# Last layer: normalise and store the first 56 node blocks while the final twelve chunks are still being processed

A Trainium2 kernel in raw Bass, reviewed for correctness before it was run.

## The reference

~~~python
import numpy as np
import jax
import jax.numpy as jnp
def _softmax(x, axis=-1):
    return jax.nn.softmax(x, axis=axis)
def _gelu(x):
    return jax.nn.gelu(x, approximate=True)
def _silu(x):
    return jax.nn.silu(x)
def _sigmoid(x):
    return jax.nn.sigmoid(x)
def _layernorm(x, axis=-1, eps=1e-05):
    m = jnp.mean(x, axis=axis, keepdims=True)
    v = jnp.var(x, axis=axis, keepdims=True)
    return (x - m) / jnp.sqrt(v + eps)
def _scatter_add(tgt, idx, src, axis=0):
    return tgt.at[idx].add(src)
def _segment_sum(src, seg, n):
    return jax.ops.segment_sum(src, seg, n)
kernel_name = 'mk_gnn_resnorm_d4_gnn_r8_646488'
def setup_inputs(seed: int=0):
    np.random.seed(seed)
    _w = jnp.asarray
    def _rec_inputs():
        import jax
        import jax.numpy as jnp
        _gk = jax.random.key(seed)
        x = -0.0005207 + 1.001 * jax.random.normal(jax.random.fold_in(_gk, 1), (8192, 32), jnp.float32)
        src = jax.random.randint(jax.random.fold_in(_gk, 2), (262144,), 0, 8192, jnp.int32)
        dst = jax.random.randint(jax.random.fold_in(_gk, 3), (262144,), 0, 8192, jnp.int32)
        _o = jnp.argsort(dst, stable=True)
        src = src[_o]
        dst = dst[_o]
        edge_attr_32 = 0.000216709 + 1.00012 * jax.random.normal(jax.random.fold_in(_gk, 12), (262144, 32), jnp.float32)
        edge_attr_4 = 0.000714719 + 1.00021 * jax.random.normal(jax.random.fold_in(_gk, 13), (262144, 4), jnp.float32)
        edge_type_64 = jax.random.randint(jax.random.fold_in(_gk, 15), (262144,), 0, 64, jnp.int32)
        edge_weight = 0.000452788 + 0.999756 * jax.random.normal(jax.random.fold_in(_gk, 16), (262144,), jnp.float32)
        return (x, src, dst, edge_attr_32, edge_attr_4, edge_type_64, edge_weight)
    x, src, dst, edge_attr_32, edge_attr_4, edge_type_64, edge_weight = _rec_inputs()
    def _L0_gnn_setup():
        import jax, jax.numpy as jnp
        import numpy as np
        N_NODES = 8192
        N_EDGES = 32768
        IN_FEAT = 32
        OUT_FEAT = 32
        NUM_RELS = 64
        key = jax.random.key(seed)
        k1, k2, k3, k4, k5 = jax.random.split(key, 5)
        feat = jax.random.normal(k1, (N_NODES, IN_FEAT), dtype=jnp.float32)
        weight = jax.random.normal(k2, (NUM_RELS, IN_FEAT, OUT_FEAT), dtype=jnp.float32)
        src = jax.random.randint(k3, (N_EDGES,), 0, N_NODES, dtype=jnp.int32)
        dst = jax.random.randint(k4, (N_EDGES,), 0, N_NODES, dtype=jnp.int32)
        etypes = jax.random.randint(k5, (N_EDGES,), 0, NUM_RELS, dtype=jnp.int32)
        return {'feat': feat, 'weight': weight, 'src': src, 'dst': dst, 'etypes': etypes}
    _L0_gnn_all = _L0_gnn_setup()
    _L0_gnn_in = {k: v for k, v in _L0_gnn_all.items() if k in ('weight',)}
    del _L0_gnn_all
    def _L1_gnn_setup():
        import jax, jax.numpy as jnp
        import numpy as np
        N_NODES = 12500
        N_EDGES = 200000
        D_FEAT = 32
        key = jax.random.key(seed)
        k1, k2, k3 = jax.random.split(key, 3)
        x = jax.random.normal(k1, (N_NODES, D_FEAT), dtype=jnp.float32)
        a = jax.random.randint(k2, (2, N_EDGES), 0, N_NODES, dtype=jnp.int64)
        e = jax.random.normal(k3, (N_EDGES,), dtype=jnp.float32)
        return {'x': x, 'a': a, 'e': e}
    _L1_gnn_all = _L1_gnn_setup()
    _L1_gnn_in = {k: v for k, v in _L1_gnn_all.items() if k in ()}
    del _L1_gnn_all
    def _L2_gnn_setup():
        import jax, jax.numpy as jnp
        import numpy as np
        N_NODES = 12500
        N_EDGES = 200000
        D_FEAT = 32
        key = jax.random.key(seed)
        kx, ke = jax.random.split(key)
        x = jax.random.normal(kx, (N_NODES, D_FEAT), dtype=jnp.float32)
        edge_index = jax.random.randint(ke, (2, N_EDGES), 0, N_NODES, dtype=jnp.int64)
        return {'x': x, 'edge_index': edge_index}
    _L2_gnn_all = _L2_gnn_setup()
    _L2_gnn_in = {k: v for k, v in _L2_gnn_all.items() if k in ()}
    del _L2_gnn_all
    def _L3_gnn_setup():
        import jax, jax.numpy as jnp
        import numpy as np
        MUL = 8
        N_NODES = 12500
        N_EDGES = 100000
        EDGE_DIM = 32
        MLP_DIM = 64
        W_NUMEL = 4 * MUL * MUL
        ALPHA = 0.25
        C110 = 1.0 / np.sqrt(3.0)
        SI_SCALE = 1.0 / np.sqrt(MUL)
        key = jax.random.key(seed)
        ks = jax.random.split(key, 10)
        node_attr = jax.random.normal(ks[0], (N_NODES, 4 * MUL), dtype=jnp.float32)
        edge_index = jax.random.randint(ks[1], (2, N_EDGES), 0, N_NODES, dtype=jnp.int64)
        edge_sh = jax.random.normal(ks[2], (N_EDGES, 4), dtype=jnp.float32)
        edge_feat = jax.random.normal(ks[3], (N_EDGES, EDGE_DIM), dtype=jnp.float32)
        W1 = jax.random.normal(ks[4], (EDGE_DIM, MLP_DIM), dtype=jnp.float32) / np.sqrt(EDGE_DIM)
        b1 = jnp.zeros((MLP_DIM,), dtype=jnp.float32)
        W2 = jax.random.normal(ks[5], (MLP_DIM, W_NUMEL), dtype=jnp.float32) / np.sqrt(MLP_DIM)
        b2 = jnp.zeros((W_NUMEL,), dtype=jnp.float32)
        si_w0 = jax.random.normal(ks[6], (MUL, MUL), dtype=jnp.float32)
        si_w1 = jax.random.normal(ks[7], (MUL, MUL), dtype=jnp.float32)
        return {'node_attr': node_attr, 'edge_index': edge_index, 'edge_sh': edge_sh, 'edge_feat': edge_feat, 'W1': W1, 'b1': b1, 'W2': W2, 'b2': b2, 'si_w0': si_w0, 'si_w1': si_w1}
    _L3_gnn_all = _L3_gnn_setup()
    _L3_gnn_in = {k: v for k, v in _L3_gnn_all.items() if k in ('W1', 'b1', 'W2', 'b2', 'si_w0', 'si_w1')}
    del _L3_gnn_all
    return {'x': x, 'src': src, 'dst': dst, 'edge_attr_32': edge_attr_32, 'edge_attr_4': edge_attr_4, 'edge_type_64': edge_type_64, 'edge_weight': edge_weight, 'L0_gnn_weight': _L0_gnn_in['weight'], 'L3_gnn_W1': _L3_gnn_in['W1'], 'L3_gnn_b1': _L3_gnn_in['b1'], 'L3_gnn_W2': _L3_gnn_in['W2'], 'L3_gnn_b2': _L3_gnn_in['b2'], 'L3_gnn_si_w0': _L3_gnn_in['si_w0'], 'L3_gnn_si_w1': _L3_gnn_in['si_w1']}
def reference(x, src, dst, edge_attr_32, edge_attr_4, edge_type_64, edge_weight, L0_gnn_weight, L3_gnn_W1, L3_gnn_b1, L3_gnn_W2, L3_gnn_b2, L3_gnn_si_w0, L3_gnn_si_w1):
    import jax
    import jax.numpy as jnp
    def _L0_gnn_ref(feat, weight, src, dst, etypes):
        import jax, jax.numpy as jnp
        import numpy as np
        N_NODES = 8192
        N_EDGES = 32768
        IN_FEAT = 32
        OUT_FEAT = 32
        NUM_RELS = 64
        w_e = jnp.take(weight, etypes, axis=0)
        h_src = jnp.take(feat, src, axis=0)
        msg = jnp.einsum('ei,eio->eo', h_src, w_e)
        out = jax.ops.segment_sum(msg, dst, num_segments=N_NODES)
        return out
    def _L1_gnn_ref(x, a, e):
        import jax, jax.numpy as jnp
        import numpy as np
        N_NODES = 12500
        N_EDGES = 200000
        D_FEAT = 32
        src = a[0]
        tgt = a[1]
        msgs = x[src] * e[:, None]
        out = jax.ops.segment_sum(msgs, tgt, num_segments=x.shape[0])
        return out
    def _L2_gnn_ref(x, edge_index):
        import jax, jax.numpy as jnp
        import numpy as np
        N_NODES = 12500
        N_EDGES = 200000
        D_FEAT = 32
        src = edge_index[0]
        dst = edge_index[1]
        msgs = jnp.take(x, src, axis=0)
        out = jax.ops.segment_sum(msgs, dst, num_segments=x.shape[0])
        return out
    def _L3_gnn_ref(node_attr, edge_index, edge_sh, edge_feat, W1, b1, W2, b2, si_w0, si_w1):
        import jax, jax.numpy as jnp
        import numpy as np
        MUL = 8
        N_NODES = 12500
        N_EDGES = 100000
        EDGE_DIM = 32
        MLP_DIM = 64
        W_NUMEL = 4 * MUL * MUL
        ALPHA = 0.25
        C110 = 1.0 / np.sqrt(3.0)
        SI_SCALE = 1.0 / np.sqrt(MUL)
        n = node_attr.shape[0]
        e = edge_sh.shape[0]
        h = jax.nn.relu(edge_feat @ W1 + b1)
        w = (h @ W2 + b2).reshape(e, 4, MUL, MUL)
        w_000, w_011, w_101, w_110 = (w[:, 0], w[:, 1], w[:, 2], w[:, 3])
        s = node_attr[:, :MUL]
        v = node_attr[:, MUL:].reshape(n, MUL, 3)
        src, dst = (edge_index[0], edge_index[1])
        s_e = s[src]
        v_e = v[src]
        sh0 = edge_sh[:, 0]
        sh1 = edge_sh[:, 1:4]
        m0 = ALPHA * (jnp.einsum('ei,eio->eo', s_e * sh0[:, None], w_000) + C110 * jnp.einsum('eim,em,eio->eo', v_e, sh1, w_110))
        m1 = ALPHA * (jnp.einsum('ei,em,eio->eom', s_e, sh1, w_011) + jnp.einsum('eim,eio->eom', v_e * sh0[:, None, None], w_101))
        out0 = jax.ops.segment_sum(m0, dst, num_segments=n)
        out1 = jax.ops.segment_sum(m1.reshape(e, MUL * 3), dst, num_segments=n).reshape(n, MUL, 3)
        out0 = out0 + SI_SCALE * (s @ si_w0)
        out1 = out1 + SI_SCALE * jnp.einsum('nim,io->nom', v, si_w1)
        return jnp.concatenate([out0, out1.reshape(n, MUL * 3)], axis=-1)
    edge_index = jnp.stack([src, dst])
    x = _layernorm(x + _L0_gnn_ref(x, L0_gnn_weight, src, dst, edge_type_64), axis=-1)
    x = _layernorm(x + _L1_gnn_ref(x, edge_index, edge_weight), axis=-1)
    x = _layernorm(x + _L2_gnn_ref(x, edge_index), axis=-1)
    x = _layernorm(x + _L3_gnn_ref(x, edge_index, edge_attr_4, edge_attr_32, L3_gnn_W1, L3_gnn_b1, L3_gnn_W2, L3_gnn_b2, L3_gnn_si_w0, L3_gnn_si_w1), axis=-1)
    return x
_drawn_inputs = setup_inputs
def setup_inputs(seed=0):
    import zlib
    import numpy as np
    out = dict(_drawn_inputs(seed))
    spreads = {'L3_gnn_b1': (0.0, 0.1), 'L3_gnn_b2': (0.0, 0.1)}
    factors = {}
    for name, (base, spread) in spreads.items():
        noise = np.random.default_rng([zlib.crc32(name.encode()), seed]).standard_normal(out[name].shape)
        drawn = base * np.exp(spread * noise) if base else spread * noise
        out[name] = jnp.asarray(drawn.astype(out[name].dtype))
    for name, factor in factors.items():
        out[name] = (out[name] * factor).astype(out[name].dtype)
    return out
~~~

## The kernel before

This version passed the check below.

Parts that the change does not touch are left out, as marked.

~~~python
from contextlib import ExitStack
import concourse.bass as bass
from concourse import mybir
P = 128
F = 32
TILES = 16
CHUNK = TILES * P
SLOTS = 4
GROUP = 4
MUL = 8
HALF = 1024
SLOT = 64
LANES = 4
SAMPLE = 4
STEP = 32
BITS = 13
STRIP_D = 64
HALF_D = 16
GROUP_D = 4
GROUPS = 8
SUPER = 8
LOADS = 6
TRIO = 3
LATE = 32
WIDE = 16
LOADS_1 = 7
COUNT_HI = 16
COUNT_SETS = 16
COUNT_IN = 3
REPEATS = 4
AHEAD = 12
AHEAD_HI = 2
AHEAD_PARTS = 5
ALU = mybir.AluOpType
ACT = mybir.ActivationFunctionType
F32 = mybir.dt.float32
I32 = mybir.dt.int32
BF16 = mybir.dt.bfloat16
F8 = mybir.dt.float8e4
U8 = mybir.dt.uint8
AX = mybir.AxisListType
ALPHA = 0.25
C110 = 3.0 ** -0.5
SI_SCALE = MUL ** -0.5
HID = 64
WN = 4 * MUL * MUL
A_END = 2 * MUL * MUL
Q_END = 3 * MUL * MUL
MA = MUL * MUL
MQ = MA + 3 * MUL
MSG = MQ + 3 * MUL * 4
ZC = 2 * MUL
SETUP_MINMAX = 8
SETUP_COL = 10
SETUP_ROW = 12
SETUP_BASE = 17
TABLE_GROUP = 4
def build(nc, x, src, dst, edge_attr_32, edge_attr_4, edge_type_64, edge_weight, L0_gnn_weight,
          L3_gnn_W1, L3_gnn_b1, L3_gnn_W2, L3_gnn_b2, L3_gnn_si_w0, L3_gnn_si_w1, out):
    NODES = x.shape[0]
    EDGES = src.shape[0]
    RELS = L0_gnn_weight.shape[0]
    BLOCKS = NODES // P
    CHUNKS = EDGES // CHUNK
    COLS = CHUNKS * TILES
    ROUNDS = CHUNKS // SLOTS
    KT = COLS // P
    HIS = NODES // P
    SUPERS = CHUNKS // SUPER
    SAMPLES = EDGES // P // SAMPLE
    STEPS = SAMPLES // STEP
    EARLY = CHUNKS - LATE
    PARTS = [(SUPER * k, SUPER) for k in range(7)] + [(56, 4), (60, 4)]
    SET_LIST = [(n, m) for n in range(len(PARTS)) for m in range(2 if n < AHEAD_PARTS else 0, CHUNKS // WIDE)]
    SETS = len(SET_LIST)
    LOAD_SETS = [i for i, (n, _) in enumerate(SET_LIST) for _ in range(PARTS[n][1] // 4)]
    AHEAD_STEPS, AHEAD_STD = 6 * (ROUNDS - AHEAD), 2 * (ROUNDS - AHEAD)
# ... lines 78 to 80 left out
    with ExitStack() as ctx:
        def sb(name, shape, dt=F32):
            return ctx.enter_context(nc.sbuf_tensor(name, shape, dt))
        def sem(name):
            return ctx.enter_context(nc.semaphore(name))
        rel_table = nc.dram_tensor("rel_table", [NODES * RELS, F], F32).ap()
        records = nc.dram_tensor("records", [EDGES + SLOT, 2], I32).ap()
        adj = nc.dram_tensor("adj", [CHUNKS, P, HIS, STRIP_D], F32).ap()
        counts = nc.dram_tensor("counts", [CHUNKS, P, HIS, STRIP_D], U8).ap()
        rows = [rel_table] + [nc.dram_tensor(f"x_rows_{n}", [NODES, F], F32).ap() for n in (1, 2, 3)]
        ARENA = 29696
# ... lines 92 to 173 left out
        assert taken[0] <= ARENA - 2 * TILES * P
        def half_part(h, at, width):
            a = half_at[h][:, at * HALF_D // 2:(at + width) * HALF_D // 2].bitcast(BF16)
            return a.rearrange("p (g c j) -> p g c j", g=HALF_D // LANES, j=LANES)
# ... lines 178 to 221 left out
        edge_in = cut(SLOTS * TILES * F).rearrange("p (s j f) -> p s j f", s=SLOTS, f=F)
        sh = sb("sh", [P, SLOTS, TILES, 4])
        edge_T = cut(GROUP * P)
        hidden = cut(2 * GROUP * GROUP * P).rearrange("p (s q n) -> p s q n", s=2, q=GROUP)[0:HID + 1]
        z = cut(2 * TILES * 5 * MUL).rearrange("p (s j f) -> p s j f", s=2, j=TILES)
        cprod = sb("cprod", [P, TILES, MUL, 3])
        prod_a = cut(GROUP * A_END).rearrange("p (j o i) -> p j o i", j=GROUP, o=MUL)
        prod_q = cut(GROUP * MUL * MUL).rearrange("p (j o i) -> p j o i", j=GROUP, o=MUL)
        prod_v = cut(GROUP * 3 * MUL * MUL).rearrange("p (j m o i) -> p j m o i", j=GROUP, m=3, o=MUL)
        q_sum = sb("q_sum", [P, GROUP, MUL])
        msg = cut(2 * TILES * MSG).rearrange("p (s j f) -> p s j f", s=2, j=TILES)
        folded = sb("folded", [P, F])
        folded_q = sb("folded_q", [P, 3 * MUL])
        HALF_BLOCKS = BLOCKS // 2
        LAST_SQ, LAST_STD = 2 * len(PARTS), AHEAD_STD + 2 * len(PARTS)
        x_parts = table_flat[:, 0:BLOCKS * 3 * F // 2].bitcast(BF16).rearrange("p (b k f) -> p b k f", b=BLOCKS, k=3)
        xn = sb("xn", [P, BLOCKS, F])
        acc = sb("acc", [P, BLOCKS + 2, F])
        x_lin = acc[:, 0:BLOCKS, :]
        cen = table_out[:, 0, :].rearrange("p (b f) -> p b f", f=F)
        sq = table_out[:, 1, :].rearrange("p (b f) -> p b f", f=F)
        st1 = sb("st1", [P, BLOCKS])
        st2 = sb("st2", [P, BLOCKS])
        st3 = sb("st3", [P, BLOCKS])
        psum = ctx.enter_context(nc.psum_tensor("psum", [P, 8, 512], F32))
        pair = [psum[:, 2 * k:2 * k + 2, :].rearrange("p a b -> p (a b)") for k in range(2)]
        bank_t = psum[:, 4, :]
        bank_h = [psum[:, 5, :], psum[:, 6, :]]
        bank_s = psum[:, 7, :]
        bank_slot = psum[:, 6, :]
        iota_bank = psum[:, 5, 0:P]
        loaded = sem("loaded")
        x_loaded = sem("x_loaded")
        rel_loaded = sem("rel_loaded")
        iota_done = sem("iota_done")
        setup = sem("setup")
        ident_done = sem("ident_done")
        turned = sem("turned")
        keys_ready = sem("keys_ready")
        meta_ready = sem("meta_ready")
        x_lin_in = sem("x_lin_in")
        x_staged = sem("x_staged")
        x_turned = sem("x_turned")
        xT_ready = sem("xT_ready")
        table_mm = sem("table_mm")
        copied = sem("copied")
        table_stored = [sem(f"table_stored_{n}") for n in range(4)]
        rows_in = [[sem(f"rows_in_{l}_{s}") for s in range(SLOTS)] for l in ("first", "middle")]
        rows_in.append(rows_in[1])
# ... lines 271 to 277 left out
        BEFORE = [0, 0, CHUNKS, 0]
# ... lines 279 to 322 left out
        strip_turned = [sem(f"strip_turned_{l}") for l in range(2)]
        zeroed = sem("zeroed")
        w3_loaded = sem("w3_loaded")
        w3_ready = sem("w3_ready")
        self_made = sem("self_made")
        self_added = sem("self_added")
        edges_in = [sem(f"edges_in_{s}") for s in range(SLOTS)]
        edges_turned = sem("edges_turned")
        edge_T_ready = sem("edge_T_ready")
        hidden_made = sem("hidden_made")
        hidden_ready = sem("hidden_ready")
        z_scaled = sem("z_scaled")
        z_free = sem("z_free")
        w_made = sem("w_made")
        pair_free = sem("pair_free")
        cprod_ready = sem("cprod_ready")
        c_ready = sem("c_ready")
        a_ready = sem("a_ready")
        pq_ready = sem("pq_ready")
        q_ready = sem("q_ready")
        half_a = sem("half_a")
        half_v = sem("half_v")
        folds = sem("folds")
        msg_ready = sem("msg_ready")
        folded_ready = sem("folded_ready")
        extra = {n: sem("extra_" + n) for n in ("window", "steps", "moved", "onehot", "scattered",
                                                 "fold", "folded", "added")}
        edge_cols = lambda a: a.rearrange("(c p j) -> p c j", p=P, j=TILES)
        node_rows = lambda a: a.rearrange("(b p) f -> p b f", p=P)
        cols3_of = lambda a: a.rearrange("p (c j) -> p c j", j=TILES)
        cols3 = lambda t: cols3_of(t[:, :])
        edge_rows = edge_attr_32.rearrange("(c p j) f -> c p (j f)", p=P, j=TILES)
        sh_rows = edge_attr_4.rearrange("(c p j) f -> c p (j f)", p=P, j=TILES)
        W3_LOADS = 16 * (4 * 5 + 3)
        def numbers_at(eng, ap, least, most):
            return nc.values_load_multi_w_load_instructions(
                ap, [eng.engine], min_val=least, max_val=most,
                skip_runtime_bounds_check_because="worked out on the chip within these bounds")[1]
        def blocks_of(eng, c):
            return numbers_at(eng, meta[0:1, bass.ds(c, 1), :].rearrange("a c k -> a (c k)"), 0, BLOCKS)
        def first_block_of(eng, c):
            return numbers_at(eng, meta[0:1, bass.ds(c, 1), 0:1].rearrange("a c k -> a (c k)"), 0, BLOCKS)[0]
        def is_dense(eng):
            eng.wait_ge(dense_known, 1)
            return numbers_at(eng, dense_ok[0:1, 0:1], 0, 1)[0]
        def is_regular(eng):
            eng.wait_ge(regular_known, 1)
            return numbers_at(eng, regular_ok[0:1, 0:1], 0, 1)[0]
        SLOT_LINKS, TAKE_LINKS = 11, 7
# ... lines 372 to 387 left out
        def _(sp):
# ... lines 389 to 396 left out
            sp.dma_start(cols3(key_i), edge_cols(edge_type_64)).then_inc(loaded, 16)
            sp.dma_start(xn[:, :, :], node_rows(x)).then_inc(x_loaded, 16)
            sp.wait_ge(packed, 3)
            sp.dma_start(records[0:EDGES, :].rearrange("(p e) w -> p e w", p=P), rec).then_inc(records_out, 16)
# ... lines 401 to 431 left out
            with sp.If(regular):
# ... lines 433 to 463 left out
                def load_counts(n):
                    i = n // 4
                    first, part_hi = 4 * SUPER * (i // 4) + SUPER * (n % 4), COUNT_HI * (i % 4)
                    sp.wait_ge(*((strip_used[1], i - COUNT_IN + 1) if i >= COUNT_IN else (strip_used[0], load_after(n))))
                    sp.dma_start(load_2[load_slot(n)].bitcast(U8).rearrange("p (s k) -> p s k", s=SUPER),
                                 counts[first:first + SUPER, :, part_hi:part_hi + COUNT_HI, :]
                                 .rearrange("s p h d -> p s (h d)")).then_inc(strip_in[1][i % COUNT_IN], 16)
                CHUNKS_IN = CHUNKS // SUPER
# ... lines 472 to 498 left out
        def _(pool):
# ... lines 500 to 515 left out
            def gather_chunk(l, s):
                pool.wait_ge(idx_in[s], pool.snap(due[s]))
                pool.reg_add(due[s], due[s], 16)
                for j in range(TILES):
                    pool.indirect_dma_start(
                        gathered[:, s, j, :], None, rows[l],
                        bass.IndirectOffsetOnAxis(ap=idx[:, s, j:j + 1], axis=0),
                    ).then_inc(group_in[s][j // GROUP] if l == 3 else rows_in[l][s], 16)
            def gather(l):
                if l >= 1:
                    pool.wait_ge(rows_out[l - 1], 16)
                with looped(pool, 0, ROUNDS):
                    for s in range(SLOTS):
# ... lines 529 to 546 left out
        def _(act):
# ... lines 548 to 565 left out
            for g in range(BLOCKS // TABLE_GROUP):
                for n in range(4):
                    table_copies(g, n)
                    table_store(g, n)
            def normalise(l, store=True):
                act.wait_ge(sq_done, 2 * l + 1)
                act.activation(sq[:, :, :], cen[:, :, :], ACT.Square).then_inc(sq_done, 1)
                act.wait_ge(std_done, 2 * l + 1)
                act.activation(st2[:, :], st1[:, :], ACT.Sqrt, bias=(epsc_out if l == 3 else epsc)[:, :], scale=1.0 / F
                               ).then_inc(std_done, 1)
                if store:
                    act.wait_ge(x_ready, l + 1)
                    act.dma_start(node_rows(out if l == 3 else rows[l + 1]), xn[:, :, :]).then_inc(rows_out[l], 16)
            def normalise_halves(l, store):
                first, last = slice(0, HALF_BLOCKS), slice(HALF_BLOCKS, BLOCKS)
                act.wait_ge(sq_done, 2 * l + 1)
                act.activation(sq[:, first, :], cen[:, first, :], ACT.Square).then_inc(sq_done, 1)
                act.wait_ge(part_sq, LAST_SQ + 2 * l - 1)
                act.activation(sq[:, last, :], cen[:, last, :], ACT.Square).then_inc(part_sq, 1)
                act.wait_ge(std_done, 2 * l + 1)
                act.activation(st2[:, first], st1[:, first], ACT.Sqrt, bias=epsc[:, :], scale=1.0 / F
                               ).then_inc(std_done, 1)
                act.wait_ge(part_std, LAST_STD + 2 * l - 1)
                act.activation(st2[:, last], st1[:, last], ACT.Sqrt, bias=epsc[:, :], scale=1.0 / F
                               ).then_inc(part_std, 1)
                if store:
                    act.wait_ge(x_ready, l + 1)
                    act.dma_start(node_rows(rows[l + 1]), xn[:, :, :]).then_inc(rows_out[l], 16)
            def normalise_part(part_of, length=SUPER):
                act.wait_ge(part_sq, part_of * 2 + 1)
                act.activation(sq_part[:, 0:length, :], cen_part[:, 0:length, :], ACT.Square).then_inc(part_sq, 1)
                act.wait_ge(part_std, part_of * 2 + AHEAD_STD + 1)
                act.activation(st2[:, 0:length], st1[:, 0:length], ACT.Sqrt, bias=epsc[:, :], scale=1.0 / F
                               ).then_inc(part_std, 1)
# ... lines 600 to 705 left out
            def hidden_units(c, s):
# ... lines 707 to 709 left out
                for q in range(GROUP):
                    act.wait_ge(hidden_made, c * GROUP + (q + 2))
                    if q == 0:
                        act.wait_ge(w_made, c * GROUP + GROUP)
                    act.activation(hidden[:, s % 2, q, :], bank_h[q % 2][0:HID + 1, :], ACT.Relu,
                                   bias=bias1[:, :]).then_inc(hidden_ready, 1)
            def scale_rows(c, s, it, g):
                act.wait_ge(group_in[s][g], it * (16 * GROUP) + 16 * GROUP)
                if g == 0:
                    act.wait_ge(edges_in[s], it * 32 + 32)
                    act.wait_ge(z_free, c + 1)
                for j in range(GROUP * g, GROUP * g + GROUP):
                    a = act.activation(z[:, s % 2, j, MUL:], gathered[:, s, j, :], ACT.Copy,
                                       scale=sh[:, s, j, 0:1])
                a.then_inc(z_scaled, 1)
            def chunk3(c, s, it, following=True):
                scale_rows(c, s, it, 0)
                if following:
                    hidden_units(c + 1, s + 1)
                scale_rows(c, s, it, 1)
                onehots(3, c, s, lambda: scale_rows(c, s, it, 2))
                scale_rows(c, s, it, 3)
            act.wait_ge(w3_ready, 1)
            hidden_units(0, 0)
            with looped(act, 0, ROUNDS - 1) as it:
                for s in range(SLOTS):
                    chunk3(it * SLOTS + s, s, it)
            for s in range(SLOTS):
                chunk3(CHUNKS - SLOTS + s, s, ROUNDS - 1, following=s + 1 < SLOTS)
            normalise(3)
            act.wait_ge(rows_out[3], 16)
        @block.tensor
        def _(pe):
            pe.wait_ge(ident_done, 1)
            pe.wait_ge(x_lin_in, 16)
            for k in range(4):
                for g in range(4 * k, 4 * k + 4):
                    t = pe.transpose(psum[:, 4 + k, P * (g % 4):P * (g % 4) + P],
                                     x_lin[:, TABLE_GROUP * g:TABLE_GROUP * g + TABLE_GROUP, :].rearrange("p b f -> p (b f)"),
                                     ident[:, :])
                t.then_inc(x_turned, 1)
            def table_group(g):
                for n in range(4):
                    for h in range(2):
                        turn = 8 * g + 2 * n + h
                        if turn >= 3:
                            pe.wait_ge(copied, turn - 2)
                        for q in (2 * h, 2 * h + 1):
                            mm = pe.matmul(psum[:, 2 * (turn % 3) + q % 2, :], table_xT[F * q:F * q + F, P * g:P * g + P],
                                           rel_w[F * q:F * q + F, 512 * n:512 * n + 512],
                                           start=True, stop=True, tile_position=(F * q, 0))
                        mm.then_inc(table_mm, 1)
            pe.wait_ge(rel_loaded, 64)
            pe.wait_ge(xT_ready, 4)
            def turn_ranges(part_of):
                if part_of == 0:
                    pe.wait_ge(setup, SETUP_MINMAX)
# ... lines 767 to 808 left out
            def scatter_extra(l, c, s):
                _, second_block, end_block = blocks_of(pe, c)
                with pe.If(second_block < end_block):
                    with looped(pe, second_block, end_block):
                        n = pe.snap(extras)
                        pe.wait_ge(extra["onehot"], n + 1)
                        pe.wait_ge(added[l], BEFORE[l] + c + 2)
                        scatter(l, s, range(TILES)).then_inc(extra["scattered"], 1)
                        pe.wait_ge(extra["added"], n + 1)
                        pe.reg_add(extras, extras, 1)
            def scatter_chunk(l, c, s, rows_due):
# ... lines 820 to 822 left out
                pe.wait_ge(onehot_ready[l], BEFORE[l] + c + 1)
                pe.wait_ge(added[l], BEFORE[l] + c + 1)
                scatter(l, s, range(TILES)).then_inc(scattered[l], 1)
            def turn_slots(due):
# ... lines 827 to 831 left out
            def strip_half(h, due, ready):
                pe.wait_ge(half_ready, ready(2 * h + 2))
                for n in range(4 * h, 4 * h + 4):
# ... lines 835 to 848 left out
                    mm.then_inc(strip_made, 1)
            def scatter_layer(l, wide):
                with looped(pe, 0, ROUNDS) as it:
                    for s in range(SLOTS):
# ... lines 853 to 879 left out
            def weight_set(i):
                part_of, m = SET_LIST[i]
                hi, length = PARTS[part_of]
                if i == 0 or SET_LIST[i - 1][0] < part_of:
                    pe.wait_ge(part_ready, part_of + 2)
                loads = [n for n in range(len(LOAD_SETS)) if LOAD_SETS[n] == i]
                by_strip = []
# ... lines 887 to 987 left out
            def edge_weights(c, s, g):
# ... lines 989 to 994 left out
                mm.then_inc(w_made, 1)
            def chunk3(c, s, it, wide, prev=True, following=True):
                if following:
                    turn_edges(c + 1, (s + 1) % SLOTS, it if s + 1 < SLOTS else it + 1)
                for g in range(GROUP):
# ... lines 1000 to 1002 left out
                    if prev and g >= 1:
                        if g == 1:
                            pe.wait_ge(onehot_ready[3], c)
                            pe.wait_ge(msg_ready, c * GROUP + 1)
                            pe.wait_ge(added[3], c)
                        mm = scatter(3, (s - 1) % SLOTS, (range(5), range(5, 11), range(11, TILES))[g - 1])
                if prev:
                    mm.then_inc(scattered[3], 1)
                    if wide:
                        scatter_extra(3, c - 1, (s - 1) % SLOTS)
            def last_layer(wide):
                self_products()
                turn_edges(0, 0, 0)
# ... lines 1016 to 1038 left out
        def _(dve):
# ... lines 1040 to 1140 left out
            link(dve.tensor_tensor(key_all[:, :], key_all[:, :], src_i.bitcast(F32), ALU.mult))
            dve.sem_inc(meta_ready, 1)
            for k in range(6):
                link(dve.tensor_reduce(late_min[0:1, 0, k:k + 1], row_min[0:1, 0, EARLY + SLOTS * k:], AX.X, ALU.min))
            for k in range(AHEAD_PARTS):
                link(dve.tensor_reduce(late_min[0:1, 0, 6 + k:7 + k], row_min[0:1, 0, TRIO * (AHEAD + 4 * k):], AX.X, ALU.min))
            link(dve.tensor_scalar(late_min[0:1, 1, 0:6], iota1[0:1, 0:6], float(SUPER * P), float(SUPER * P), ALU.mult, ALU.add))
            link(dve.tensor_scalar(late_min[0:1, 1, 6:11], iota1[0:1, 0:AHEAD_PARTS], float(SUPER * P), None, ALU.mult))
            link(dve.tensor_reduce(late_min[0:1, 0, 11:12], row_min[0:1, 0, CHUNKS - SLOTS:], AX.X, ALU.min))
            link(dve.tensor_scalar(late_min[0:1, 1, 11:12], iota1[0:1, 0:1], float(PARTS[8][0] * P), None, ALU.mult))
            link(dve.tensor_tensor(late_min[0:1, 2, 0:12], late_min[0:1, 0, 0:12], late_min[0:1, 1, 0:12], ALU.is_ge))
            link(dve.tensor_tensor(row_i[0:1, 0, :], meta[0:1, :, 2], meta[0:1, :, 1], ALU.subtract))
            link(dve.tensor_reduce(late_min[0:1, 3, 0:1], row_i[0:1, 0, :], AX.X, ALU.max))
            link(dve.tensor_scalar(late_min[0:1, 2, 12:13], late_min[0:1, 3, 0:1], 0.0, None, ALU.is_le))
            dve.tensor_reduce(regular_ok[:, :], late_min[0:1, 2, 0:13], AX.X, ALU.min).then_inc(regular_known, 1)
            dve.wait_ge(w3_loaded, W3_LOADS)
            raw = w2_raw[:, :].rearrange("h (k i o) -> h k o i", k=4, i=MUL)
            w2_a = w2[:, 0:A_END].rearrange("h (o k i) -> h k o i", o=MUL, k=2)
            oi = lambda ap: ap.rearrange("h (o i) -> h o i", o=MUL)
            dve.tensor_scalar(w2_a[:, 0], raw[:, 3], C110, None, ALU.mult)
            dve.tensor_copy(w2_a[:, 1], raw[:, 0])
            dve.tensor_copy(oi(w2[:, A_END:Q_END]), raw[:, 1])
            dve.scalar_tensor_tensor(w_self[:, :], stack[:, :], 1.0 / SI_SCALE, w_self[:, :], ALU.mult, ALU.add)
            dve.tensor_copy(oi(w2[:, Q_END:WN]), raw[:, 2]).then_inc(w3_ready, 1)
            def normalise(l, by_gathers=True):
                if l == 0:
                    dve.wait_ge(x_loaded, 16)
                elif by_gathers or l == 3:
                    dve.wait_ge(rows_out[l - 1], 16)
                whole = acc[:, 0:BLOCKS, :] if l == 3 else xn[:, :, :]
                if l == 3:
                    pass
                elif by_gathers:
                    link(dve.tensor_tensor(xn[:, :, :], xn[:, :, :], acc[:, 0:BLOCKS, :], ALU.add))
                else:
                    wide = SUPER if l == 1 else 4
                    by_quarter = xn[:, :, :].rearrange("p (m g a) f -> p m g (a f)", m=wide, g=4)
                    link(dve.tensor_tensor(by_quarter, by_quarter,
                                           psum[:, 0:4, :].rearrange("p g (m n) -> p m g n", m=wide), ALU.add))
                link(dve.tensor_reduce(st1[:, :], whole, AX.X, ALU.add))
                link(dve.tensor_scalar(st1[:, :], st1[:, :], 1.0 / F, None, ALU.mult))
                dve.tensor_tensor(cen[:, :, :], whole, st1[:, :].unsqueeze(2).to_broadcast([P, BLOCKS, F]),
                                  ALU.subtract).then_inc(sq_done, 1)
                if l < 2 and by_gathers:
                    link(dve.memset(acc[:, :, :], 0.0))
                dve.wait_ge(sq_done, 2 * l + 2)
                dve.tensor_reduce(st1[:, :], sq[:, :, :], AX.X, ALU.add).then_inc(std_done, 1)
                dve.wait_ge(std_done, 2 * l + 2)
                link(dve.reciprocal(st3[:, :], st2[:, :]))
                dve.tensor_tensor(xn[:, :, :], cen[:, :, :], st3[:, :].unsqueeze(2).to_broadcast([P, BLOCKS, F]),
                                  ALU.mult).then_inc(x_ready, 1)
            def normalise_halves(l):
                wide = (SUPER if l == 1 else 4) // 2
                halves = [slice(0, HALF_BLOCKS), slice(HALF_BLOCKS, BLOCKS)]
                for h, at in enumerate(halves):
# ... lines 1196 to 1201 left out
                    dve.tensor_tensor(cen[:, at, :], xn[:, at, :], mean, ALU.subtract
                                      ).then_inc((sq_done, part_sq)[h], 1)
                for h, at in enumerate(halves):
                    if h == 0:
                        dve.wait_ge(sq_done, 2 * l + 2)
                    else:
                        dve.wait_ge(part_sq, LAST_SQ + 2 * l)
                    dve.tensor_reduce(st1[:, at], sq[:, at, :], AX.X, ALU.add).then_inc((std_done, part_std)[h], 1)
                for h, at in enumerate(halves):
                    scale = st3[:, at].unsqueeze(2).to_broadcast([P, HALF_BLOCKS, F])
                    if h == 0:
                        dve.wait_ge(std_done, 2 * l + 2)
                    else:
                        dve.wait_ge(part_std, LAST_STD + 2 * l)
# ... lines 1216 to 1219 left out
                    else:
                        scaled.then_inc(x_ready, 1)
            def normalise_part(part_of, first=None, length=SUPER):
                blocks = bass.ds(part_of * SUPER if first is None else first, length)
                cen, sq = cen_part[:, 0:length, :], sq_part[:, 0:length, :]
                mean = st1[:, 0:length].unsqueeze(2).to_broadcast([P, length, F])
                scale = st3[:, 0:length].unsqueeze(2).to_broadcast([P, length, F])
                dve.wait_ge(part_ready, part_of + 1)
                dve.tensor_tensor(cen, xn[:, blocks, :], acc[:, blocks, :], ALU.add).then_inc(part_steps, 1)
                dve.wait_ge(part_steps, part_of * 4 + AHEAD_STEPS + 1)
                dve.tensor_reduce(st1[:, 0:length], cen, AX.X, ALU.add).then_inc(part_steps, 1)
                dve.wait_ge(part_steps, part_of * 4 + AHEAD_STEPS + 2)
                dve.tensor_scalar(st1[:, 0:length], st1[:, 0:length], 1.0 / F, None, ALU.mult).then_inc(part_steps, 1)
                dve.wait_ge(part_steps, part_of * 4 + AHEAD_STEPS + 3)
                dve.tensor_tensor(cen, cen, mean, ALU.subtract).then_inc(part_sq, 1)
                dve.wait_ge(part_sq, part_of * 2 + 2)
                dve.tensor_reduce(st1[:, 0:length], sq, AX.X, ALU.add).then_inc(part_std, 1)
                dve.wait_ge(part_std, part_of * 2 + AHEAD_STD + 2)
                dve.reciprocal(st3[:, 0:length], st2[:, 0:length]).then_inc(part_steps, 1)
                dve.wait_ge(part_steps, part_of * 4 + AHEAD_STEPS + 4)
                dve.tensor_tensor(xn[:, blocks, :], cen, scale, ALU.mult).then_inc(part_ready, 1)
            dve.wait_ge(table_mm, 2 * BLOCKS)
            link(dve.memset(acc[:, :, :], 0.0))
# ... lines 1243 to 1276 left out
            def half_strip(s, h, due, made):
# ... lines 1278 to 1283 left out
                dve.tensor_tensor(oh_lo[h], iota_bank.unsqueeze(1).to_broadcast([P, HALF_D, P]),
                                  slot_T[:, 0, first_d:first_d + HALF_D].unsqueeze(2).to_broadcast([P, HALF_D, P]),
                                  ALU.is_equal).then_inc(half_ready, 1)
                dve.tensor_tensor(oh_hi[h], over(iota_hi, HIS), wide(1, HIS), ALU.is_equal).then_inc(hi_made, 1)
                dve.wait_ge(hi_made, made)
                for x in range(3):
# ... lines 1290 to 1315 left out
            def add_extra(l, c, s, second_block, end_block):
                with dve.If(second_block < end_block):
                    cols = bass.ds(c * TILES, TILES)
                    dve.wait_ge(added[l], BEFORE[l] + c + 2)
                    dve.tensor_copy(window[:, :], base[:, bass.ds(c, 1)]).then_inc(extra["window"], 1)
                    dve.reg_add(extra_chunks, extra_chunks, 1)
# ... lines 1322 to 1402 left out
            def strip_round(due, made, chunk, next_slots, first=False, ahead=None):
                for h in range(2 * SLOTS):
# ... lines 1405 to 1414 left out
                    if h == TRIO:
                        next_slots()
            def late_chunk(c, s, following=True):
                add_chunk(0, c, s)
                if following:
# ... lines 1420 to 1423 left out
            def last_round():
                for s in range(SLOTS):
                    late_chunk(CHUNKS - SLOTS + s, s, following=s + 1 < SLOTS)
                dve.wait_ge(added[0], CHUNKS + 1)
            LINKS = 26
            def level(start):
# ... lines 1430 to 1434 left out
            def by_strips():
# ... lines 1436 to 1455 left out
                add_chunk(0, EARLY - 1, TRIO - 1)
                dve.wait_ge(added[0], EARLY + 1)
                chunk_onehot(EARLY, 0)
                dve.wait_ge(strip_made, GROUPS * CHUNKS)
                dve.tensor_reduce(found_col[:, 0:1], found[:, 0:ROUNDS], AX.X, ALU.add)
                dve.tensor_reduce(found_col[:, 1:2], repeats[:, 0:ROUNDS], AX.X, ALU.max).then_inc(found_ready, 1)
                dve.wait_ge(found_turned, 2)
                link(dve.tensor_reduce(found_row[:, 0:1], bank_slot[0:1, 0:P], AX.X, ALU.add))
# ... lines 1464 to 1469 left out
                with dve.If(dense):
# ... lines 1471 to 1484 left out
                    normalise_halves(1)
                    dve.wait_ge(x_ready, 2)
                    for at in (slice(0, HALF_BLOCKS), slice(HALF_BLOCKS, BLOCKS)):
                        rest_h = rest[:, at, :]
# ... lines 1489 to 1491 left out
                        link(dve.tensor_tensor(rest_h, rest_h, x_parts[:, at, 1, :], ALU.subtract))
                        dve.tensor_copy(x_parts[:, at, 2, :], rest_h).then_inc(parts_ready, 1)
                    dve.wait_ge(strip_turned[1], 1)
                    dve.sem_inc(slot_freed, 2 * CHUNKS)
# ... lines 1496 to 1508 left out
            def by_gathers():
# ... lines 1510 to 1517 left out
                for s in range(SLOTS):
                    add_chunk(0, CHUNKS - SLOTS + s, s, True)
                    if s + 1 < SLOTS:
                        chunk_onehot(CHUNKS - SLOTS + s + 1, s + 1)
                dve.wait_ge(added[0], CHUNKS + 1)
                normalise(0)
                dve.wait_ge(weight_in, 16)
# ... lines 1525 to 1530 left out
            def self_sums():
                link(dve.memset(acc[:, BLOCKS:, :], 0.0))
                with looped(dve, 0, BLOCKS // 4) as g:
                    dve.wait_ge(self_made, g + 2)
                    dve.tensor_scalar(acc[:, bass.ds(g * 4, 4), :], psum[:, 0:4, 0:F], SI_SCALE / ALPHA, None,
                                      ALU.mult).then_inc(self_added, 1)
            def messages(c, s, it):
                dve.wait_ge(edges_in[s], it * 32 + 32)
                zs = z[:, s % 2]
                v = gathered[:, s, :, MUL:F].rearrange("p j (i m) -> p j i m", m=3)
                sh1 = sh[:, s, :, 1:4]
                for g in range(GROUP):
# ... lines 1543 to 1555 left out
                    dve.wait_ge(cprod_ready, group + 1)
                    dve.tensor_reduce(zs[:, tiles, 0:MUL], cprod[:, tiles, :, :], AX.X, ALU.add).then_inc(c_ready, 1)
                    def product_v(m):
                        return dve.tensor_tensor(prod_v[:, :, m], split(w[:, :, Q_END:WN], MUL),
# ... lines 1560 to 1571 left out
                    dve.wait_ge(msg_ready, group + 1)
                    dve.tensor_reduce(q_sum[:, :, :], prod_q[:, :, :, :], AX.X, ALU.add).then_inc(q_ready, 1)
                    dve.wait_ge(a_ready, group + 1)
                    dve.tensor_reduce(split(to[:, :, 0:MA], MUL),
                                      prod_a[:, :, :, :].rearrange("p j o (k i) -> p j o i k", k=2), AX.X, ALU.add
                                      ).then_inc(half_a, 1)
                    dve.wait_ge(pair_free, group + 3)
                    half = prod_v[:, :, :, :, :].rearrange("p j m o i -> p j (m o) i")
                    dve.tensor_reduce(split(to[:, :, MQ:MSG], 4), half.rearrange("p j n (k i) -> p j n i k", k=2),
                                      AX.X, ALU.add).then_inc(half_v, 1)
                    dve.wait_ge(q_ready, group + 2)
                    dve.tensor_tensor(split(to[:, :, MA:MQ], 3),
                                      q_sum[:, :, :].unsqueeze(3).to_broadcast([P, GROUP, MUL, 3]),
                                      sh1[:, tiles].unsqueeze(2).to_broadcast([P, GROUP, MUL, 3]), ALU.mult
                                      ).then_inc(msg_ready, 1)
            def release(c):
                dve.wait_ge(msg_ready, c * GROUP + (GROUP + 1))
                dve.sem_inc(z_free, 1)
                dve.sem_inc(slot_freed, 1)
            def last_layer(wide):
                self_sums()
                messages(0, 0, 0)
                release(0)
                for s in range(1, SLOTS):
                    messages(s, s, 0)
                    add_chunk(3, s - 1, s - 1, wide)
                    release(s)
                with looped(dve, 1, ROUNDS) as it:
                    for s in range(SLOTS):
                        messages(it * SLOTS + s, s, it)
                        add_chunk(3, it * SLOTS + (s - 1), (s - 1) % SLOTS, wide)
                        release(it * SLOTS + s)
                add_chunk(3, CHUNKS - 1, SLOTS - 1, wide, bank_t)
                dve.wait_ge(added[3], CHUNKS + 1)
                normalise(3)
            start = chain[0]
            regular = is_regular(dve)
            with dve.If(regular):
                by_strips()
                last_layer(False)
            chain[0] = start
            with dve.Else():
                by_gathers()
                last_layer(True)
    return nc
_INS = ["x", "src", "dst", "edge_attr_32", "edge_attr_4", "edge_type_64", "edge_weight", "L0_gnn_weight",
        "L3_gnn_W1", "L3_gnn_b1", "L3_gnn_W2", "L3_gnn_b2", "L3_gnn_si_w0", "L3_gnn_si_w1"]
def kernel(**inputs):
    import numpy as np
    import concourse.bacc as bacc
    from concourse.bass_utils import run_bass_kernel_spmd
    nc = bacc.Bacc("TRN2", target_bir_lowering=False, num_devices=1)
    arrays, args = {}, []
    for name in _INS:
        a = np.ascontiguousarray(inputs[name])
        arrays[f"in_{name}"] = a
        args.append(nc.dram_tensor(f"in_{name}", a.shape, mybir.dt.from_np(a.dtype), kind="ExternalInput").ap())
    args.append(nc.dram_tensor("out", arrays["in_x"].shape, F32, kind="ExternalOutput").ap())
    build(nc, *args)
    return run_bass_kernel_spmd(nc, [arrays], core_ids=[0]).results[0]["out"]
~~~

## The change

Edges are sorted by destination, so by chunk 116 of 128 the first 56 of the 64 node blocks have received every message of the last layer. On the regular path the kernel now works out mean, deviation and scaled rows for those blocks between the last twelve chunks, and stores them early. The final scaling moves to the scalar engine, which now also makes the squares block by block, using per-partition bias and scale. Only the remaining eight blocks are normalised after the last chunk, which shortens the tail; the irregular path keeps the old whole-array normalisation.

~~~diff
--- before.py
+++ after.py
@@ -30,8 +30,10 @@
 REPEATS = 4
 AHEAD = 12
 AHEAD_HI = 2
 AHEAD_PARTS = 5
+DONE = 56
+LAST = 3
 ALU = mybir.AluOpType
 ACT = mybir.ActivationFunctionType
 F32 = mybir.dt.float32
 I32 = mybir.dt.int32
@@ -242,8 +244,10 @@
         sq = table_out[:, 1, :].rearrange("p (b f) -> p b f", f=F)
         st1 = sb("st1", [P, BLOCKS])
         st2 = sb("st2", [P, BLOCKS])
         st3 = sb("st3", [P, BLOCKS])
+        neg_mean = sb("neg_mean", [P, DONE])
+        shift = sb("shift", [P, DONE])
         psum = ctx.enter_context(nc.psum_tensor("psum", [P, 8, 512], F32))
         pair = [psum[:, 2 * k:2 * k + 2, :].rearrange("p a b -> p (a b)") for k in range(2)]
         bank_t = psum[:, 4, :]
         bank_h = [psum[:, 5, :], psum[:, 6, :]]
@@ -343,8 +347,9 @@
         half_a = sem("half_a")
         half_v = sem("half_v")
         folds = sem("folds")
         msg_ready = sem("msg_ready")
+        done_steps = sem("done_steps")
         folded_ready = sem("folded_ready")
         extra = {n: sem("extra_" + n) for n in ("window", "steps", "moved", "onehot", "scattered",
                                                  "fold", "folded", "added")}
         edge_cols = lambda a: a.rearrange("(c p j) -> p c j", p=P, j=TILES)
@@ -730,15 +735,60 @@
                 onehots(3, c, s, lambda: scale_rows(c, s, it, 2))
                 scale_rows(c, s, it, 3)
             act.wait_ge(w3_ready, 1)
             hidden_units(0, 0)
-            with looped(act, 0, ROUNDS - 1) as it:
+            with looped(act, 0, ROUNDS - LAST) as it:
                 for s in range(SLOTS):
                     chunk3(it * SLOTS + s, s, it)
-            for s in range(SLOTS):
-                chunk3(CHUNKS - SLOTS + s, s, ROUNDS - 1, following=s + 1 < SLOTS)
-            normalise(3)
-            act.wait_ge(rows_out[3], 16)
+            def square_done(part_of):
+                act.wait_ge(done_steps, 2)
+                for b in range(DONE * part_of // 3, DONE * (part_of + 1) // 3):
+                    a = act.activation(sq[:, b, :], acc[:, b, :], ACT.Square, bias=neg_mean[:, b:b + 1])
+                if part_of == 2:
+                    a.then_inc(done_steps, 1)
+            def deviation_done():
+                act.wait_ge(done_steps, 4)
+                act.activation(st2[:, 0:DONE], st1[:, 0:DONE], ACT.Sqrt, bias=epsc_out[:, :], scale=1.0 / F
+                               ).then_inc(done_steps, 1)
+            def scale_done(part_of):
+                act.wait_ge(done_steps, 7)
+                for b in range(DONE * part_of // 3, DONE * (part_of + 1) // 3):
+                    a = act.activation(xn[:, b, :], acc[:, b, :], ACT.Identity, scale=st3[:, b:b + 1],
+                                       bias=shift[:, b:b + 1])
+                if part_of == 2:
+                    a.then_inc(done_steps, 1)
+                    act.wait_ge(done_steps, 8)
+                    act.dma_start(node_rows(out)[:, 0:DONE, :], xn[:, 0:DONE, :]).then_inc(rows_out[3], 16)
+            def last_rows():
+                rest = slice(DONE, BLOCKS)
+                act.wait_ge(sq_done, 2 * 3 + 1)
+                act.activation(sq[:, rest, :], cen[:, rest, :], ACT.Square).then_inc(sq_done, 1)
+                act.wait_ge(std_done, 2 * 3 + 1)
+                act.activation(st2[:, rest], st1[:, rest], ACT.Sqrt, bias=epsc_out[:, :], scale=1.0 / F
+                               ).then_inc(std_done, 1)
+                act.wait_ge(x_ready, 3 + 1)
+                act.dma_start(node_rows(out)[:, rest, :], xn[:, rest, :]).then_inc(rows_out[3], 16)
+                act.wait_ge(rows_out[3], 32)
+            regular = is_regular(act)
+            with act.If(regular):
+                for n in range(LAST * SLOTS):
+                    c = CHUNKS - LAST * SLOTS + n
+                    chunk3(c, n % SLOTS, c // SLOTS, following=c + 1 < CHUNKS)
+                    if n in (4, 5, 6):
+                        square_done(n - 4)
+                    if n == 8:
+                        deviation_done()
+                    if n >= 9:
+                        scale_done(n - 9)
+                last_rows()
+            with act.Else():
+                with looped(act, ROUNDS - LAST, ROUNDS - 1) as it:
+                    for s in range(SLOTS):
+                        chunk3(it * SLOTS + s, s, it)
+                for s in range(SLOTS):
+                    chunk3(CHUNKS - SLOTS + s, s, ROUNDS - 1, following=s + 1 < SLOTS)
+                normalise(3)
+                act.wait_ge(rows_out[3], 16)
         @block.tensor
         def _(pe):
             pe.wait_ge(ident_done, 1)
             pe.wait_ge(x_lin_in, 16)
@@ -1161,8 +1211,21 @@
             dve.tensor_copy(w2_a[:, 1], raw[:, 0])
             dve.tensor_copy(oi(w2[:, A_END:Q_END]), raw[:, 1])
             dve.scalar_tensor_tensor(w_self[:, :], stack[:, :], 1.0 / SI_SCALE, w_self[:, :], ALU.mult, ALU.add)
             dve.tensor_copy(oi(w2[:, Q_END:WN]), raw[:, 2]).then_inc(w3_ready, 1)
+            def normalise_rest():
+                at = slice(DONE, BLOCKS)
+                rows_of = [P, BLOCKS - DONE, F]
+                link(dve.tensor_reduce(st1[:, at], acc[:, at, :], AX.X, ALU.add))
+                link(dve.tensor_scalar(st1[:, at], st1[:, at], 1.0 / F, None, ALU.mult))
+                dve.tensor_tensor(cen[:, at, :], acc[:, at, :], st1[:, at].unsqueeze(2).to_broadcast(rows_of),
+                                  ALU.subtract).then_inc(sq_done, 1)
+                dve.wait_ge(sq_done, 2 * 3 + 2)
+                dve.tensor_reduce(st1[:, at], sq[:, at, :], AX.X, ALU.add).then_inc(std_done, 1)
+                dve.wait_ge(std_done, 2 * 3 + 2)
+                link(dve.reciprocal(st3[:, at], st2[:, at]))
+                dve.tensor_tensor(xn[:, at, :], cen[:, at, :], st3[:, at].unsqueeze(2).to_broadcast(rows_of),
+                                  ALU.mult).then_inc(x_ready, 1)
             def normalise(l, by_gathers=True):
                 if l == 0:
                     dve.wait_ge(x_loaded, 16)
                 elif by_gathers or l == 3:
@@ -1595,16 +1658,43 @@
                 for s in range(1, SLOTS):
                     messages(s, s, 0)
                     add_chunk(3, s - 1, s - 1, wide)
                     release(s)
-                with looped(dve, 1, ROUNDS) as it:
+                with looped(dve, 1, ROUNDS if wide else ROUNDS - LAST) as it:
                     for s in range(SLOTS):
                         messages(it * SLOTS + s, s, it)
                         add_chunk(3, it * SLOTS + (s - 1), (s - 1) % SLOTS, wide)
                         release(it * SLOTS + s)
+                def means_done():
+                    dve.wait_ge(added[3], CHUNKS - LAST * SLOTS + 1)
+                    dve.tensor_reduce(st1[:, 0:DONE], acc[:, 0:DONE, :], AX.X, ALU.add).then_inc(done_steps, 1)
+                    dve.wait_ge(done_steps, 1)
+                    dve.tensor_scalar(neg_mean[:, :], st1[:, 0:DONE], -1.0 / F, None, ALU.mult).then_inc(done_steps, 1)
+                def squares_done():
+                    dve.wait_ge(done_steps, 3)
+                    dve.tensor_reduce(st1[:, 0:DONE], sq[:, 0:DONE, :], AX.X, ALU.add).then_inc(done_steps, 1)
+                def scales_done():
+                    dve.wait_ge(done_steps, 5)
+                    dve.reciprocal(st3[:, 0:DONE], st2[:, 0:DONE]).then_inc(done_steps, 1)
+                    dve.wait_ge(done_steps, 6)
+                    dve.tensor_tensor(shift[:, :], neg_mean[:, :], st3[:, 0:DONE], ALU.mult).then_inc(done_steps, 1)
+                for n in range(0 if wide else LAST * SLOTS):
+                    c = CHUNKS - LAST * SLOTS + n
+                    messages(c, n % SLOTS, c // SLOTS)
+                    add_chunk(3, c - 1, (n - 1) % SLOTS, wide)
+                    release(c)
+                    if n == 2:
+                        means_done()
+                    if n == 7:
+                        squares_done()
+                    if n == 8:
+                        scales_done()
                 add_chunk(3, CHUNKS - 1, SLOTS - 1, wide, bank_t)
                 dve.wait_ge(added[3], CHUNKS + 1)
-                normalise(3)
+                if wide:
+                    normalise(3)
+                else:
+                    normalise_rest()
             start = chain[0]
             regular = is_regular(dve)
             with dve.If(regular):
                 by_strips()
~~~

## The check

The check is the build for the chip, then a run in the instruction-level simulator with its race detector on. The run must end, and the outputs must be finite and agree with the reference within bounds. The ways it can end:

A. it passes
B. a data race: two accesses to the same memory (SBUF, PSUM or DRAM) that nothing orders, a PSUM bank conflict among them
C. a semaphore race: a wait that different increments can meet, or an increment or clear that is not ordered with a wait and can change what the wait sees
D. deadlock or hang: instructions wait on each other for ever, whether the build finds the cycle, the simulator stops, or the run times out
E. NaN or inf turns up in an output or on the way
F. wrong values: finite, but they differ from the reference by more than the check allows
G. a read of memory that was never written or still holds another tile's data, or an access out of bounds
H. the build refuses the kernel: no space, an operand or instruction that the hardware rules do not allow, or a check of the builder such as low-precision accumulation
I. the chip stops the program with an error

## The review, before the run

**Are blocks 0–55 final (least trust).** `means_done` waits `added[3] >= CHUNKS - LAST * SLOTS + 1` = 117. The other waits treat `added` as starting at 1, so this means chunks 0..115 have been added.

Chunk 116 starts at edge 237568 of 262144. With uniform sorted destinations that is node 7424, with a deviation of about 5 nodes, so block 57 or 58. `DONE` ends at node 7168, and the margin is about 50 deviations.

The `regular` test does not prove this. For k=5 it asks only `row_min[116:] >= 6144`, which is block 48. That is a weak guard, but these inputs never reach the gap. Later additions write acc at block 57 or above, disjoint from what ACT reads.

**done_steps.**
- DVE makes 1 (sums) and 2 (`neg_mean`).
- ACT makes 3 on the last square.
- DVE makes 4 (square sums).
- ACT makes 5 (Sqrt).
- DVE makes 6 (reciprocal) and 7 (`shift`).
- ACT makes 8 on the last scaling.

Each increment follows a wait on the value before it, so no two can be swapped. Only the last activation of a batch increments. ACT's queue is strict FIFO by the Trainium skill's PSUM page, and `scale_rows` already relies on this with `a.then_inc(z_scaled, 1)`. DVE read-after-write pairs (`st1` to `neg_mean`, `st3` to `shift`) each have a wait between them.

**Deadlock.** DVE cannot finish `messages(c)` without `scale_rows(c, s, it, 3)`, which is the end of ACT's `chunk3(c)`. So ACT finishes `chunk3(c)` needing nothing from DVE after `messages(c)`.
- ACT waits for 2 after chunk 120; DVE gives it after `release(118)`.
- DVE waits for 3 after `release(123)`; ACT gives it after chunk 122.
- ACT waits for 4 after chunk 124; DVE gives it after `release(123)`.
- DVE waits for 5 after `release(124)`; ACT gives it after chunk 124.
- ACT waits for 7 after chunk 125; DVE gives it after `release(124)`.

There is no cycle.

**Trip counts.** ACT loops 29 rounds (chunks 0–115), then does 12 unrolled chunks. Since 116 is divisible by 4, `n % SLOTS` is the right slot and `c // SLOTS` gives 29..31. Its Else does rounds 29 and 30, then four chunks. DVE does rounds 1..28 after the first, then 12; `(n - 1) % SLOTS` gives 3 for chunk 115. Releases and additions are as many as before. The thirds 0–18, 18–37 and 37–56 cover all 56 blocks.

**Buffers reused early.** `sq` is in `table_out`, and is now written while layer 3 runs. The visible layer-3 buffers are either `cut` from the arena or their own `sb`. The definition of `table_out` is hidden. `x_parts` in `table_flat` must survive layer 2, when the loads seem to fill the arena, so the table is probably outside it.

`xn` is now written by ACT. Its earlier readers are ordered: the store of rows 3 through Pool's wait on `rows_out[2]` and the gathers, and any use in the self products through `self_made`. `st1`, `st2` and `st3` are split at column 56. `cen` is touched only in the rest.

**Tail.** `normalise_rest` gives `sq_done`, `std_done` and `x_ready` the same increments as `normalise(3)`, and three links as before. `last_rows` matches these with waits 7, 7 and 4. The two stores read and write disjoint slices and add 16 each; ACT waits for 32, so both have landed. The Else still waits for 16.

**Branch.** `is_regular(act)` reads the same word as the other engines, after `regular_known`. If `regular_ok` lay in reused scratch this late read would be wrong, but every engine reads it unsynchronised with later work, so a tensor of its own is likely.

**Numerics and build.** Square of acc − mean, Sqrt with `epsc_out`, then acc·r − mean·r is the same layernorm in fp32. Bias and scale as `[P, 1]` operands are legal. The new tensors cost 448 bytes per partition, plus one semaphore; room for them cannot be seen.

Chances: A 0.86, B 0.05, C 0.01, D 0.02, E 0.005, F 0.025, G 0.01, H 0.015, I 0.005.
Forecast: A.

## The result

The version passed the check. It also gave the right result on a Trainium2 chip.

## Which parts matter

Each of these was run through the same check:

- the change without its part at lines 734 to 740 (from `with looped(act, 0, ROUNDS - 1) as it:`) of the kernel before: deadlocked ("DeadlockException: Deadlock detected! / simulate(): machine quiescent with 41 timeline(s) still parked — deadlock: /   core 0 I-18718: parked on DeviceAcquire { device: Engine { engine: PE, component: WAIT_STAGE }, role: OTHER, parts: DeviceParts { mask: 65535, mode: 0 } }")
- the change without its part at lines 1599 to 1606 (from `with looped(dve, 1, ROUNDS) as it:`) of the kernel before: deadlocked ("DeadlockException: Deadlock detected! / simulate(): machine quiescent with 17 timeline(s) still parked — deadlock: /   core 0 I-2137: parked on SemWait { wait: SyncWait { sync_type: semaphore, id: 165, ant_name: Some("idx_in_1"), wait_mode: sem_ge_reg, wait_value: None, wait_reg: Some("Pool_Pool_idx_due_1_snap_2134") }, receive_overhead_ns: 8 }")

## Why

**The new branch is the one the check ran.** Either ablated version is the earlier kernel again on its Else path. With the ACT part (lines 734 to 740) left out, a wide DVE does what it did before. With the DVE part (lines 1599 to 1606) left out, ACT's Else also does what it did before. Both deadlocked, so these inputs take the regular path, and the pass covers the new code.

**The handshake needs both sides.**
- With the ACT part left out, DVE still runs `means_done` after `release(118)`, which brings `done_steps` to 2. After `release(123)` it reaches `dve.wait_ge(done_steps, 3)`. That third increment belongs to ACT's `square_done(2)`, placed after `chunk3` of chunk 122, and it is gone.
- With the DVE part left out, ACT finishes chunk 120 and stops in `square_done(0)` at `act.wait_ge(done_steps, 2)`. `means_done` no longer exists to raise it.

In neither case is there a cycle; the increment is simply missing. The tool names a PE timeline in the first run and Pool's `idx_in_1` in the second. That these only queue behind the stopped engine is read from the code; the messages do not state it.

**Why the full version does not stall.** ACT's scaling of chunk c comes before DVE's messages of chunk c, so each DVE result must be produced early enough.
- Step 2 is made after `release(118)` and wanted after ACT's chunk 120.
- Step 3 is made after ACT's chunk 122 and wanted after `release(123)`.
- Step 4 is made after `release(123)` and wanted after ACT's chunk 124.
- Step 5 is made after ACT's chunk 124 and wanted after `release(124)`.
- Step 7 is made after `release(124)` and wanted after ACT's chunk 125.

Moving `means_done` to n == 5 would put it behind the messages of chunk 121. ACT scales that chunk only after `square_done(0)`, so the two would wait for each other (not run).

**Blocks 0 to 55 are complete when read.** `added[3]` is c + 2 once chunk c has been added, as `added[3], CHUNKS + 1` after chunk 127 shows. So the 117 in `CHUNKS - LAST * SLOTS + 1` means chunks up to 115. Chunk 116 starts at sorted edge 237568, near node 7424 = 58 × 128, about 50 deviations beyond node 7168 where `DONE` ends. Later additions therefore write other blocks.

How well the branch test guards this on other graphs depends on `iota1`, whose filling is in lines left out. The k = 5 entry asks row minima from chunk 116 on to reach `iota1[5]` × 1024 + 1024. If `iota1` starts at 0 that is 6144, and a graph that passes with such a chunk starting between nodes 6144 and 7168 would get early means that miss messages. If it starts at 1 that is 7168, just where `DONE` ends. The second reading is likelier: entry 11 multiplies `iota1[0:1, 0:1]` by `float(PARTS[8][0] * P)`, which would test nothing with a first value of 0. No run tests the guard.

**Counts in `done_steps`.** Each of the eight increments after the first follows a wait on the value before it; the first follows the wait on `added[3]`. For the squares, and again for the scaled rows, ACT increments only on the activation of block 55. That covers all three batches if activations finish in the order of issue; the Trainium skill's PSUM page states that ScalarE's queue is strict FIFO.

**Output.** Two stores write `0:DONE` and `rest`, each adding 16 to `rows_out[3]`, and `act.wait_ge(rows_out[3], 32)` waits for the total. Keeping 16 there would have let ACT go on before both had landed (not run). The tail repeats the earlier increments of `sq_done`, `std_done` and `x_ready`.

**Numerics.** `neg_mean` as the Square bias, and `st3` with `shift` as scale and bias, give the same layernorm up to rounding.

**Not settled.** The new Else branch was not exercised by these inputs. The place of `table_out`, which holds `sq`, is in lines left out; only the clean race detector and right values speak for it.

## On a chip

The version also gave the right result on a Trainium2 chip, so the simulator pass leaves little open for these inputs; the ablated versions and an irregular graph are not shown on a chip. Letting only the last activation of a batch signal rests on ScalarE's queue being strict FIFO. Whether the early stores save time rests on nothing shown.

## The review in hindsight

The forecast was right. The deciding step was the "Deadlock" section, which set each wait of `done_steps` against the chunk after which the other engine supplies it. Both runs with a part left out deadlocked; by the code, they stop where that table says an increment is needed.

The review also separated what the inputs guarantee (chunk 116 starts at block 57 or 58) from what the `regular` test guarantees, and put its least trust there. Its figure of block 48 takes `iota1` to start at 0, which the printed lines do not show; entry 11 of the test makes a start of 1, and so block 56, likelier. No run tests the guard.

One thing it took without saying so: that these inputs reach the regular branch at all. The forecast did not hang on it, since the Else path was counted too, but the ablated runs are what establish it. Its doubts about `regular_ok` being overwritten and about space for the new tensors are closed by the pass.

## What to carry to other kernels

When work is slotted between the chunks of a running pipeline, write for each wait the chunk after which the other engine makes the increment, and check that the maker needs nothing that lies behind the waiter. Add both sides together: here either side alone deadlocked, and the one timeline printed of each run's 41 and 17 parked ones was at PE and at Pool, not a DVE or ACT wait on the new semaphore. When two DMAs in flight share a semaphore, wait for their total; the skill's DMA page says that an intermediate value does not tell which bytes have landed.
